# A change to a kernel

A Trainium2 kernel in raw Bass. Each change is traced through the code before it is run; then its result is given, and at the end why.

## The inputs

From the reference program:

~~~python
kernel_name = 'mk_adj_resnorm_d1_adj_r2_d5c88d'
_drawn_inputs = setup_inputs
def setup_inputs(seed: int=0):
    np.random.seed(seed)
    _w = jnp.asarray
    def _rec_inputs():
        import jax
        import jax.numpy as jnp
        _gk = jax.random.key(seed)
        x = -0.0005207 + 1.001 * jax.random.normal(jax.random.fold_in(_gk, 1), (2048, 256), jnp.float32)
        _a = jax.random.bernoulli(jax.random.fold_in(_gk, 2), 0.00390625, (2048, 2048))
        _a = jnp.logical_or(_a, jnp.swapaxes(_a, -1, -2))
        _a = jnp.logical_or(_a, jnp.eye(2048, dtype=bool))
        adj = _a.astype(jnp.int32)
        return (x, adj)
    x, adj = _rec_inputs()
    def _L0_gnn_setup():
        import jax, jax.numpy as jnp
        import numpy as np
        N = 2048
        STATE_DIM = 256
        OUTPUT_DIM = 256
        N_STEPS = 5
        W_STD = 0.02
        def _lin_params(key, out_dim, in_dim):
            W = jax.random.normal(key, (out_dim, in_dim), dtype=jnp.float32) * W_STD
            b = jnp.zeros((out_dim,), dtype=jnp.float32)
            return (W, b)
        key = jax.random.key(seed)
        ks = jax.random.split(key, 10)
        prop_state = jax.random.normal(ks[0], (N, STATE_DIM), dtype=jnp.float32)
        A = jax.random.randint(ks[1], (N, N), 0, 2, dtype=jnp.int64)
        in_W, in_b = _lin_params(ks[2], STATE_DIM, STATE_DIM)
        out_W, out_b = _lin_params(ks[3], STATE_DIM, STATE_DIM)
        r_W, r_b = _lin_params(ks[4], STATE_DIM, 3 * STATE_DIM)
        z_W, z_b = _lin_params(ks[5], STATE_DIM, 3 * STATE_DIM)
        h_W, h_b = _lin_params(ks[6], STATE_DIM, 3 * STATE_DIM)
        o1_W, o1_b = _lin_params(ks[7], STATE_DIM, STATE_DIM)
        o2_W, o2_b = _lin_params(ks[8], OUTPUT_DIM, STATE_DIM)
        return {'prop_state': prop_state, 'A': A, 'in_W': in_W, 'in_b': in_b, 'out_W': out_W, 'out_b': out_b, 'r_W': r_W, 'r_b': r_b, 'z_W': z_W, 'z_b': z_b, 'h_W': h_W, 'h_b': h_b, 'o1_W': o1_W, 'o1_b': o1_b, 'o2_W': o2_W, 'o2_b': o2_b}
    _L0_gnn_all = _L0_gnn_setup()
    _L0_gnn_in = {k: v for k, v in _L0_gnn_all.items() if k in ('in_W', 'in_b', 'out_W', 'out_b', 'r_W', 'r_b', 'z_W', 'z_b', 'h_W', 'h_b', 'o1_W', 'o1_b', 'o2_W', 'o2_b')}
    del _L0_gnn_all
    return {'x': x, 'adj': adj, 'L0_gnn_in_W': _L0_gnn_in['in_W'], 'L0_gnn_in_b': _L0_gnn_in['in_b'], 'L0_gnn_out_W': _L0_gnn_in['out_W'], 'L0_gnn_out_b': _L0_gnn_in['out_b'], 'L0_gnn_r_W': _L0_gnn_in['r_W'], 'L0_gnn_r_b': _L0_gnn_in['r_b'], 'L0_gnn_z_W': _L0_gnn_in['z_W'], 'L0_gnn_z_b': _L0_gnn_in['z_b'], 'L0_gnn_h_W': _L0_gnn_in['h_W'], 'L0_gnn_h_b': _L0_gnn_in['h_b'], 'L0_gnn_o1_W': _L0_gnn_in['o1_W'], 'L0_gnn_o1_b': _L0_gnn_in['o1_b'], 'L0_gnn_o2_W': _L0_gnn_in['o2_W'], 'L0_gnn_o2_b': _L0_gnn_in['o2_b']}
def setup_inputs(seed=0):
    import zlib
    import numpy as np
    out = dict(_drawn_inputs(seed))
    spreads = {'L0_gnn_in_b': (0.0, 0.298),
     'L0_gnn_out_b': (0.0, 0.1),
     'L0_gnn_r_b': (0.0, 2.0),
     'L0_gnn_z_b': (0.0, 2.0),
     'L0_gnn_h_b': (0.0, 0.8),
     'L0_gnn_o1_b': (0.0, 0.1),
     'L0_gnn_o2_b': (0.0, 0.1)}
    factors = {'L0_gnn_r_W': 200.0}
    for name, (base, spread) in spreads.items():
        noise = np.random.default_rng([zlib.crc32(name.encode()), seed]).standard_normal(out[name].shape)
        drawn = base * np.exp(spread * noise) if base else spread * noise
        out[name] = jnp.asarray(drawn.astype(out[name].dtype))
    for name, factor in factors.items():
        out[name] = (out[name] * factor).astype(out[name].dtype)
    return out
~~~

## The kernel

This version passes the check below. Parts that the changes do not touch are left out, as marked.

~~~python
from contextlib import ExitStack
import concourse.bass as bass
from concourse import mybir
F32 = mybir.dt.float32
F32R = mybir.dt.float32r
I32 = mybir.dt.int32
U32 = mybir.dt.uint32
U16 = mybir.dt.uint16
U8 = mybir.dt.uint8
ALU = mybir.AluOpType
ACT = mybir.ActivationFunctionType
P = 128
CW = 512
# ... lines 14 to 16 left out
def wait(eng, sem, value):
    if not isinstance(value, int) or value > 0:
        eng.wait_ge(sem, value)
def fast_path(nc, block, flag, flag_ready, y_stored, x, adj, in_W, in_b, out_W, out_b, r_W, r_b, z_W, z_b, h_W, h_b,
              o1_W, o1_b, o2_W, o2_b, out):
    N, D = x.shape
    NB, NC, DB = N // P, N // CW, D // P
    BC = CW // P
    NG = 3
    R, Z, H = range(NG)
    HI, LO = range(2)
    NP = NB // 2
    RING, STAGES = 4, 3
    LEAD = RING
# ... lines 31 to 35 left out
    S_TWO, TWO = NC * DB, DB
# ... lines 37 to 56 left out
    with ExitStack() as ctx:
        def sb(name, shape, dt=F32):
            return ctx.enter_context(nc.sbuf_tensor(name, shape, dt))
        def sem(name):
            return ctx.enter_context(nc.semaphore(name))
        ident = sb("ident", [P, P])
# ... lines 63 to 66 left out
        stateT = sb("stateT", [P, DB, N])
        fold = sb("fold", [P, 2, DB, NG, D], F32R)
        own = sb("own", [P, 2, DB, NG, D], F32R)
        t_flat = sb("t_flat", [P, 2 * 3 * CW], F32R)
# ... lines 71 to 73 left out
        degree = sb("degree", [P, N], U16)
# ... lines 75 to 80 left out
        x_raw = work[:, :, :].rearrange("p a w -> p (a w)").rearrange("p (b d) -> p b d", d=D)
# ... lines 82 to 94 left out
        above = sb("above", [P, NC * NP])
        differ = sb("differ", [P, 2 * NC])
# ... lines 97 to 110 stand in the diff
        deg_scratch = res.rearrange("p c w -> p (c w)")[:, NR + 2 * D:NR + 4 * D]
        staged = [stage[:, n] for n in range(STAGES)]
        staged.append(a8[:, 0, NB // 2:, :].bitcast(I32).rearrange("p b w -> p (b w)").rearrange("p (j w) -> p j w", j=2))
        for h in range(2):
            staged.append(a8[:, 1, h * NB // 2:(h + 1) * NB // 2, :].bitcast(I32)
# ... lines 116 to 118 left out
        IN_RES = len(staged)
        staged += [res[:, c, :].bitcast(I32).rearrange("p (j w) -> p j w", j=2) for c in range(NC - 1)]
        AGAIN = [*range(STAGES), *range(IN_RES, len(staged))]
        def slot_of(q):
            late_q = q - len(staged)
# ... lines 124 to 129 stand in the diff
        FIRST_CHECK = (LAST - 1) * (NC - 1) * 2 * DB
        flat_stage = stage[:, :, :, :].rearrange("p s a w -> p (s a w)")
# ... lines 132 to 137 left out
        SQ, NQ = 32, P // 32
# ... lines 139 to 146 left out
        bank = [ctx.enter_context(nc.psum_tensor(f"bank{i}", [P, CW], F32)) for i in range(8)]
        SQ, NQ = 32, P // 32
# ... lines 149 to 156 left out
        stage_loaded = [sem(f"f_stage_loaded{i}") for i in range(len(staged))]
        x_loaded = [sem(f"f_x_loaded{c}") for c in range(NC)]
# ... lines 159 to 161 left out
        r_loaded = [sem(f"f_r_loaded{k}") for k in range(NG)]
        w_loaded = [sem(f"f_w_loaded{g}") for g in range(1, NG)]
# ... lines 164 to 169 stand in the diff
        deg_part_ready = sem("f_deg_part_ready")
        degree_done = sem("f_degree_done")
# ... lines 172 to 181 left out
        x_turned = sem("f_x_turned")
        x_read = sem("f_x_read")
        prep_done = sem("f_prep_done")
        prep_hi = sem("f_prep_hi")
        prep_read = sem("f_prep_read")
        pair_stored = sem("f_pair_stored")
        pair_ready = sem("f_pair_ready")
# ... lines 189 to 203 left out
        turned = sem("f_turned")
# ... lines 205 to 207 left out
        o_stored = sem("f_o_stored")
# ... lines 209 to 236 left out
        y_dve = sem("f_y_dve")
# ... lines 238 to 251 stand in the diff
            return bank[(n + 8 - N_PREP % 8) % 8]
        out_v = out.rearrange("(b p) d -> p b d", p=P)
        x_v = x.rearrange("(b p) d -> p b d", p=P)
# ... lines 255 to 261 left out
        def _(sp):
            def turn_store(t, k):
                sp.wait_ge(turned, DB * (t * NC + k + 1))
                wait(sp, rows_loaded[k], 16 * NQ * NQ * t)
                sp.dma_start(turned_dram[k].rearrange("r a c m d -> (r a) (c m d)"),
                             turned_T.rearrange("p c b e d -> p (c b e d)")).then_inc(turn_stored[k], 16)
            def turn_move(t):
                k = NC - 1
                sp.wait_ge(turned, DB * NC * (t + 1))
                for n in range(NQ - 1):
                    for r in range(NQ):
                        sp.dma_start(rows[n * SQ:(n + 1) * SQ, LO, k * BC:(k + 1) * BC, :].bitcast(F32)
                                     .rearrange("a b (e r d) -> a (b e) r d", e=DB, r=NQ)[:, :, r, :],
                                     turned_T[r * SQ:(r + 1) * SQ, n].rearrange("p b e d -> p (b e) d")).then_inc(rows_loaded[k], 16)
            def turn_load(t, k):
                sp.wait_ge(turn_stored[k], 16 * (t + 1))
                if t == 0:
                    sp.wait_ge(pair_used, (NC - 1) * NP + 2 * (k + 1))
# ... lines 280 to 289 left out
            for k in range(2):
                sp.dma_start(gate_raw[R][:, :, k * D:(k + 1) * D], r_v[:, :, k * D:(k + 1) * D]).then_inc(r_loaded[k], 16)
            for n, (w, s) in enumerate(((in_W, in_loaded), (out_W, out_loaded))):
                sp.dma_start(lin_raw[:, n], w.rearrange("(b p) k -> p b k", p=P)).then_inc(s, 16)
# ... lines 294 to 317 stand in the diff
                        sp.wait_ge(x_plus, k + 1)
                        sp.dma_start(x_dram[:, k * BC:(k + 1) * BC, :], x_raw[:, k * BC:(k + 1) * BC, :]).then_inc(x_kept[k], 16)
                    if q == IN_RES - 1:
                        for n, b in ((R, r_b), (Z, z_b), (H, h_b), (NG, o1_b)):
                            sp.dma_start(bias[:, n], b.rearrange("(b p) -> p b", p=P), allow_slow_non_contiguous=True)\
                              .then_inc(b_loaded, 16)
                    if loads > 1:
                        before = slot if loads == 2 else q - len(AGAIN)
# ... lines 326 to 331 stand in the diff
            turn_store(0, 2)
            turn_load(0, 2)
            turn_move(0)
            for t in range(1, LAST):
# ... lines 336 to 339 left out
                if t == LAST - 1:
                    sp.wait_ge(squares_turned, NQ)
# ... lines 342 to 350 left out
            sp.dma_start(t_flat[:, 0:4 * DB * D].bitcast(F32), o_dram).then_inc(o_back, 16)
# ... lines 352 to 355 left out
            for a, b in zip(starts, starts[1:]):
                dve_blocks, pool_blocks = (sum(m < b for m in blocks) for blocks in (BY_DVE, BY_POOL))
                wait(sp, y_dve, dve_blocks)
                wait(sp, y_pool, pool_blocks)
# ... lines 360 to 362 left out
        def _(pool):
            nc.gpsimd.memset(ident[:, :], 0.0).then_inc(zeroed, 1)
# ... lines 365 to 377 left out
            def sum_bytes(c):
                pool.wait_ge(pair_stored, (c + 1) * NP)
                pool.wait_ge(pair_ready, IN_SUMS + 1)
                wait(pool, deg_part_ready, c)
                n = c * (len(TREE) - 1)
                for level, w in enumerate(TREE):
                    src = words[:, c, :] if level == 0 else deg_sum[:, :]
                    wait(pool, byte_sum, n)
                    add(deg_sum[:, 0:w], src[:, 0:w], src[:, w:2 * w], deg_summed if level == len(TREE) - 1 else byte_sum)
                    n += level < len(TREE) - 1
            def sum_blocks(side, some):
# ... lines 389 to 394 left out
                for n in some:
                    out_, u, v, op = steps[n]
                    if n >= 2:
                        pool.wait_ge(summed, 6 * side + n)
# ... lines 399 to 405 stand in the diff
                nc.gpsimd.tensor_tensor(xc, xc, o2_bb[:, :].unsqueeze(1).broadcast_to([P, BC, D]), ALU.add).then_inc(x_plus, 1)
# ... lines 407 to 409 left out
            pool.wait_ge(pair_ready, (NC - 1) * NP + 4)
            pool.wait_ge(pair_stored, (NC - 1) * NP + 4)
            sum_blocks(0, range(2))
            pool.wait_ge(state_new, 2 * TWO)
# ... lines 414 to 420 left out
            nc.gpsimd.tensor_tensor(hid_c[c % 2][LO][:, e, :], stateT[:, e, c * CW:(c + 1) * CW],
                                    hid_c[c % 2][HI][:, e, :].bitcast(F32), ALU.subtract).then_inc(hid_lo_pool, 1)
# ... lines 423 to 427 left out
        def _(pe):
# ... lines 429 to 432 left out
            def degrees(c):
                pe.wait_ge(deg_part_ready, c + 1)
                nc.tensor.matmul(t_bank[:, :], ones_r[:, :], deg_part[:, :], start=True, stop=True).then_inc(degree_done, 1)
            def multiply(c, p, d, tile, first, last, goes_on=False):
                for jj in range(2):
                    j = 2 * p + jj
                    for part in (HI, LO):
                        m = nc.tensor.matmul(u_bank[2 * (c % 2) + d][:, :], rows[:, part, j, d * P:(d + 1) * P], tile[:, jj, :],
                                             start=(first and jj == 0 and part == HI), stop=(last and jj == 1 and part == LO),
                                             skip_group_check=goes_on)
# ... lines 443 to 449 stand in the diff
                        pe.wait_ge(x_split, p // 2 + 1)
                    for d in range(DB):
                        last = multiply(c, p, d, ring[:, p % RING], p == 0, p == NP - 1)
                        if p == NP - 1 and d == 0:
# ... lines 454 to 462 left out
            def aggregate_pair(t, side):
                pe.wait_ge(u_lo, t * S_TWO + side * 2 * TWO)
                for n, (kind, p) in enumerate(ORDER):
                    tile = ring[:, n % RING]
                    if n in BY_ACT:
                        pe.wait_ge(pair_ready, groups(t, side, len(BY_ACT), S_PAIR + BY_ACT.index(n) + 1))
# ... lines 469 to 485 left out
                    else:
                        if side == 0:
                            pe.wait_ge(row_lo, row_count(t, (p // 2, p % 2)))
                        for d in range(DB):
# ... lines 490 to 492 left out
                            last = multiply(kind, p, d, tile, restart, p == NP - 1, kind == 0)
                            if p == NP - 1 and d == 0:
                                last.then_inc(agg_done, 1)
                    last.then_inc(pair_used, 1)
# ... lines 497 to 503 stand in the diff
                for s in range(2 * DB):
                    g, e = s // DB, s % DB
                    wait(pe, gate_read, t * S_GATE + c * GATE + s - 2)
# ... lines 507 to 512 left out
                    if s == 0:
                        pe.wait_ge(u_lo, t * S_TWO + (c + 1) * TWO)
# ... lines 515 to 517 left out
                for e in range(DB):
                    s = 2 * DB + e
                    wait(pe, gate_read, t * S_GATE + c * GATE + s - 2)
# ... lines 521 to 524 left out
                pe.wait_ge(rs_lo, t * S_TWO + (c + 1) * TWO)
                for e in range(DB):
                    own_part(g_bank[(2 * DB + e) % 3], H, e, rs_c, True).then_inc(gate_done, 1)
# ... lines 528 to 537 left out
            def step(t, first=False):
# ... lines 539 to 545 left out
                else:
                    for side in range(2):
                        aggregate_pair(t, side)
# ... lines 549 to 566 stand in the diff
                        def fold_product(k, m, first, last_one):
                            return nc.tensor.matmul(b_[:, k * D:(k + 1) * D], lin_raw[:, m // DB, m % DB, k * P:(k + 1) * P],
                                                    gate_T[g % 2][:, m, :], start=first, stop=last_one)
                        if g == R:
                            for _ in range(KEEP_WARM):
                                nc.tensor.matmul(bank[1][:, 0:P], ident[:, :], ones[:, :], start=True, stop=True)
                            for n_, loaded in enumerate((in_loaded, out_loaded)):
                                pe.wait_ge(prep_read, times_read((n_, g)))
# ... lines 575 to 578 left out
                        else:
                            for n_ in range(2):
                                pe.wait_ge(prep_read, times_read((n_, g)))
                            for k in range(DB):
# ... lines 583 to 593 stand in the diff
                        for k in range(DB):
                            for b in range(DB):
                                kk = first_block + k
                                last = nc.tensor.transpose(b_[:, (k * DB + b) * P:(k * DB + b + 1) * P],
                                                           raw[:, b, kk * P:(kk + 1) * P], ident[:, :])
# ... lines 599 to 603 left out
            def hidden(c):
                v = fin_c[c]
                for k in range(DB):
                    pe.wait_ge(fin_lo, c * DB + k + 1)
                    for e in range(DB):
                        if k == 0:
                            wait(pe, hid_act, (c - 1) * DB + e + 1)
# ... lines 611 to 614 left out
            def output(c):
# ... lines 616 to 623 left out
                for b in range(BC):
                    for k in range(DB):
                        last = three(out_bank[c][b // 2][:, b % 2 * D:(b % 2 + 1) * D],
                                     v[HI][:, k, b * P:(b + 1) * P], v[LO][:, k, b * P:(b + 1) * P],
                                     o_w[:, HI, 1, k, :], o_w[:, LO, 1, k, :], k == 0, k == DB - 1)
                    if b % 2 == 1:
                        last.then_inc(o_done, 1)
            pe.wait_ge(const_ready, 8)
            pe.wait_ge(ones_ready, 1)
# ... lines 633 to 639 stand in the diff
            for side in range(2):
                aggregate_pair(LAST, side)
# ... lines 642 to 652 left out
        def _(act):
            def high(out_, in_, s):
                nc.scalar.activation(out_, in_, ACT.Copy).then_inc(s, 1)
            def expand_staged(c, p):
                q = c * NP + p
                wait(act, pair_used, q + 1 - RING)
# ... lines 659 to 661 left out
            def cast(t, side, k):
# ... lines 663 to 668 left out
                if kind in (P6, P7, P3):
# ... lines 670 to 672 left out
                    nc.scalar.activation(ring[:, n % RING].rearrange("p j w -> p (j w)"), sums[:, 1 - side, m, h * 2 * CW:(h + 1) * 2 * CW],
                                         ACT.Identity, bias=minus[:, m // 2:m // 2 + 1]).then_inc(pair_ready, 1)
# ... lines 675 to 677 left out
            def copy_p1(t, side):
# ... lines 679 to 681 left out
                else:
                    act.wait_ge(u_lo, t * S_TWO + TWO)
                nc.scalar.activation(temp[0], u_bank[0][:, :], ACT.Copy).then_inc(p1_copied, 1)
            def u_source(c, d):
                return (u_bank[0][:, :], temp[0], gates[:, H, 0, :], gates[:, H, 1, :])[2 * (c % 2) + d]
            def split_u(t, c, d, first):
                if first and d == 0 or (c % 2, d) == (0, 0):
                    act.wait_ge(agg_done, t * NC + c + 1)
                elif first:
                    act.wait_ge(pair_used, (c + 1) * NP)
                else:
                    act.wait_ge(mixed, groups(t, c // 2, 6, C12 + 2 * (c % 2) + d - 1))
                wait(act, u_used, t * NC + c)
                high(u_c[:, HI, d, :], u_bank[2 * (c % 2) + d][:, :] if first else u_source(c, d), u_hi)
# ... lines 696 to 701 stand in the diff
                k = NC - 1
                act.wait_ge(turned, DB * NC * (t + 1))
                for n in range(NQ - 1, NQ):
                    for r in some:
                        act.dma_start(rows[n * SQ:(n + 1) * SQ, LO, k * BC:(k + 1) * BC, :].bitcast(F32)
                                      .rearrange("a b (e r d) -> a (b e) r d", e=DB, r=NQ)[:, :, r, :],
                                      turned_T[r * SQ:(r + 1) * SQ, n].rearrange("p b e d -> p (b e) d")).then_inc(rows_loaded[k], 16)
            def row_high(t, k, h):
                if k in ADDED:
                    act.wait_ge(t_raw, (t - 1) * 4 + ADDED.index(k) + 1)
                    if k == T2 and isinstance(t, int) and t == 1:
                        act.wait_ge(o_stored, 16)
# ... lines 714 to 718 left out
                elif k == "b11":
                    act.wait_ge(rows_loaded[0], 16 * NQ * NQ * t)
                    high(rows[:, HI, 0:BC, 0:P], rows[:, LO, 0:BC, 0:P].bitcast(F32), row_hi)
                else:
                    act.wait_ge(rows_loaded[k], 16 * NQ * NQ * t)
# ... lines 724 to 730 left out
            def rs_high(t, c, e):
                wait(act, gate_done, t * S_GATE + c * GATE)
                act.wait_ge(rs_ready, t * S_TWO + c * TWO + e + 1)
                high(rs_c[:, HI, e, :], tmp[:, e, :], rs_hi)
            def gate_chunk(t, c, first, last):
                if first and c < NC - 1:
                    degree_part(c)
                if first and c == 0:
                    act.wait_ge(b_loaded, 16 * (NG + 1))
                if c == NC - 1 or c == 1 and not first:
                    return gate_chunk_two(t, c, first, last)
                for s in range(GATE):
                    if (c, s) == (NC - 2, 2 * DB - 1) and not last:
                        row_high(t + 1, T1, 0)
                        row_high(t + 1, T2, 0)
# ... lines 746 to 751 stand in the diff
                        final_split(FINAL_AT[c, s])
# ... lines 753 to 764 left out
            def gate_chunk_two(t, c, first, last):
# ... lines 766 to 795 left out
                gate(t, c, 3)
# ... lines 797 to 805 stand in the diff
            def final_high(c, e):
                act.wait_ge(state_new, LAST * S_TWO + c * TWO + e + 1)
                high(fin_c[c][HI][:, e, :], stateT[:, e, c * CW:(c + 1) * CW], fin_hi)
# ... lines 809 to 811 left out
            def hidden_tanh(c, e):
                act.wait_ge(hid_done, c * DB + e + 1)
                nc.scalar.activation(stateT[:, e, c * CW:(c + 1) * CW], u_bank[e][:, :], ACT.Tanh,
                                     bias=bias[:, NG, e:e + 1]).then_inc(hid_act, 1)
            def hidden_high(c, e):
                act.wait_ge(hid_act, c * DB + e + 1)
                wait(act, o_done, (c - 1) * (BC // 2))
# ... lines 819 to 848 left out
            def step(t, first=False, last=False):
# ... lines 850 to 859 stand in the diff
                    for c in range(NC):
# ... lines 861 to 863 left out
                else:
                    for side in range(2):
                        aggregate_pair(t, side)
                        for c in range(2 * side, 2 * side + 2):
# ... lines 868 to 875 stand in the diff
                        if what == "x":
                            x_high(m)
                        elif what == "turned":
                            turned_x(m)
                        else:
                            expand_staged(0, m)
            def x_high(m):
                act.wait_ge(x_loaded[m], 16)
# ... lines 884 to 890 stand in the diff
            with act.Fori(1, LAST) as t:
# ... lines 892 to 920 left out
        def _(dve):
            def low(out_, in_, hi_, s):
                nc.vector.tensor_tensor(out_, in_, hi_.bitcast(F32), ALU.subtract).then_inc(s, 1)
# ... lines 924 to 932 left out
            def mix(t, side, what):
# ... lines 934 to 943 left out
                    dve.wait_ge(p1_copied, groups(t, side, 1, 1))
# ... lines 945 to 950 stand in the diff
                    dve.wait_ge(rows_loaded[0], 16 * NQ * NQ * t)
                    if t == 1:
                        dve.wait_ge(deg_part_ready, NC)
                else:
                    if k == T2:
                        dve.wait_ge(rows_loaded[1], 16 * NQ * NQ * t)
# ... lines 957 to 961 left out
                raw = lambda b, d: rows[:, LO, b:b + BC, d * P:(d + 1) * P].bitcast(F32)
                first_, second = (s.rearrange("p (b d) -> p b d", b=BC) for s in temp)
                out_, a, b = {T1: (first_, raw(0, 1), raw(0, 0)), T2: (second, raw(BC, 1), first_),
                              T4: (first_, raw(BC, 0), second), T3: (second, second, raw(0, 0))}[k]
                nc.vector.tensor_tensor(out_, a, b, ALU.subtract).then_inc(t_raw, 1)
            def store_pair(c, p):
                q = c * NP + p
                slot, loads = slot_of(q)
# ... lines 970 to 975 stand in the diff
                nc.vector.tensor_scalar(a8[:, c, 2 * p:2 * p + 2, :], staged[slot].bitcast(U32), 1.0, 0.0,
                                        ALU.mult, ALU.max, accum_out=above[:, q:q + 1]).then_inc(pair_stored, 1)
            def pack(i):
# ... lines 979 to 987 left out
                wait(dve, packed, i)
# ... lines 989 to 994 left out
            def check(n):
                if n == 0:
                    dve.wait_ge(squares_moved, 16 * NQ * NQ)
                wait(dve, check_read, n)
# ... lines 999 to 1003 left out
            def split_u(t, c, d):
                dve.wait_ge(u_hi, t * S_TWO + c * TWO + d + 1)
                source = u_bank[2 * (c % 2) + d][:, :] if t == 0 or (c % 2, d) == (0, 0) else (temp[0], gates[:, H, 0, :], gates[:, H, 1, :])[2 * (c % 2) + d - 1]
                low(u_c[:, LO, d, :], source, u_c[:, HI, d, :], u_lo)
            def split_state(t, c, e):
                dve.wait_ge(st_hi, t * S_TWO + c * TWO + e + 1)
# ... lines 1010 to 1044 left out
            def rs(t, c, e):
# ... lines 1046 to 1048 left out
                if c == NC - 1 or c == 1 and t > 0:
                    dve.wait_ge(state_new, t * S_TWO + (c - 1) * TWO + e + 1)
                nc.vector.tensor_tensor(tmp[:, e, :], gates[:, R, e, :], stateT[:, e, c * CW:(c + 1) * CW],
                                        ALU.mult).then_inc(rs_ready, 1)
            def rs_low(t, c, e):
                dve.wait_ge(rs_hi, t * S_TWO + c * TWO + e + 1)
                low(rs_c[:, LO, e, :], tmp[:, e, :], rs_c[:, HI, e, :], rs_lo)
            def update(t, c, between=None, first_gate=None):
                old = [stateT[:, e, c * CW:(c + 1) * CW] for e in range(DB)]
                n = 2 * (t * S_TWO + c * TWO)
                for e in range(DB):
                    dve.wait_ge(gate_act, t * S_GATE + c * GATE + H * DB + e + 1)
                    nc.vector.tensor_tensor(tmp[:, e, :], gates[:, H, e, :], old[e], ALU.subtract).then_inc(chain, 1)
                if first_gate:
                    first_gate()
                for e in range(DB):
                    dve.wait_ge(chain, n + e + 1)
                    nc.vector.tensor_tensor(tmp[:, e, :], tmp[:, e, :], gates[:, Z, e, :], ALU.mult).then_inc(chain, 1)
# ... lines 1067 to 1071 left out
            def turn_state(t, k):
                n = 2 * (t * S_TWO + k * TWO)
                for e in range(DB):
                    dve.wait_ge(chain, n + 2 * DB)
                    dve.wait_ge(state_new, t * S_TWO + k * TWO + e + 1)
                    nc.vector.transpose(turned_T[:, :, :, e, :].rearrange("p c b d -> p b c d"),
                                        stateT[:, e, k * CW:(k + 1) * CW].rearrange("p (b c d) -> p b c d", b=BC, c=NQ)).then_inc(turned, 1)
            ROWS_AT = {(2, 2): [("add", T1), ("add", T2)], (2, 3): [("low", ROWS[0]), ("low", ROWS[1]), ("add", T4), ("add", T3)],
                       (3, 3): [("low", op) for op in ROWS[2:7]]}
            def gate_chunk(t, c, first, last):
# ... lines 1082 to 1086 left out
                def final(s):
                    if last and (c, s) == (NC - 1, 2):
                        split_hidden(1)
                    if last and (c, s) in FINAL_AT:
                        final_split(FINAL_AT[c, s])
# ... lines 1092 to 1097 stand in the diff
                        if what == "add":
                            t_add(t + 1, k)
                        else:
                            row_low(t + 1, *k)
                if first:
                    dve.wait_ge(degree_done, c + 1)
                    nc.vector.tensor_copy(degree[:, c * CW:(c + 1) * CW], t_bank[:, :]).then_inc(degree_read, 1)
# ... lines 1105 to 1163 left out
            def test_symmetry(t, n):
                i = (t - 1) * (NC - 1) * 2 * DB + n
# ... lines 1166 to 1171 stand in the diff
                elif 0 <= i - FIRST_CHECK < NPK * NC:
                    check(i - FIRST_CHECK)
# ... lines 1174 to 1215 left out
            def step(t, first=False, last=False):
# ... lines 1217 to 1224 stand in the diff
                    aggregate(t, 1)
# ... lines 1226 to 1229 left out
                else:
                    for side in range(2):
                        aggregate_pair(t, side)
                        for c in range(2 * side, 2 * side + 2):
                            gate_chunk(t, c, first, last)
                            if last and c == NPK - 1:
# ... lines 1236 to 1243 stand in the diff
                        dve.wait_ge(prep_done, n + 1)
                        nc.vector.tensor_copy(gate_T[g % 2][:, kind * DB:(kind + 1) * DB, :].rearrange("p k d -> p (k d)"),
                                              prep_bank(n)[:, :]).then_inc(prep_read, 1)
                    for what, m in DVE_AHEAD.get((kind, g), ()):
# ... lines 1248 to 1251 left out
            def x_low(m):
                dve.wait_ge(x_hi, m + 1)
                low(rows[:, LO, m * BC:(m + 1) * BC, :], x_raw[:, m * BC:(m + 1) * BC, :],
                    rows[:, HI, m * BC:(m + 1) * BC, :], x_split)
            def degree_weight(g):
# ... lines 1257 to 1263 left out
                for e in range(DB):
                    wait(dve, deg_w_ready, g * DB + e)
# ... lines 1266 to 1360 left out
def general_path(nc, block, flag, flag_ready, fast_stored, fast_stores, x, adj, in_W, in_b, out_W, out_b, r_W, r_b, z_W, z_b, h_W, h_b,
                 o1_W, o1_b, o2_W, o2_b, out):
    N, D = x.shape
    NB = N // P
    NC = N // CW
    DB = D // P
    BC = CW // P
    NG = 3
    KB = NG * DB
    R, Z, H = range(NG)
    with ExitStack() as ctx:
        def sb(name, shape, dt=F32):
            return ctx.enter_context(nc.sbuf_tensor("g_" + name, shape, dt))
        def pb(name, shape, dt=F32):
            return ctx.enter_context(nc.psum_tensor("g_" + name, shape, dt))
        def sem(name):
            return ctx.enter_context(nc.semaphore("g_" + name))
        a_dram = nc.dram_tensor("a_dram", [N, N], F32, kind="Internal").ap()
        at_dram = nc.dram_tensor("at_dram", [N, N], F32, kind="Internal").ap()
        ident = sb("ident", [P, P])
        xb = sb("xb", [P, NB, D])
        stateT = sb("stateT", [P, DB, N])
        lin_raw = sb("lin_raw", [P, 4, DB, D])
        lin_T = sb("lin_T", [P, 4, DB, D])
        gate_raw = sb("gate_raw", [P, DB, NG * D])
# ... lines 1386 to 1403 left out
        bank = [pb(f"bank{i}", [P, CW]) for i in range(8)]
# ... lines 1405 to 1438 left out
        x_v = x.rearrange("(b p) d -> p b d", p=P)
# ... lines 1440 to 1715 left out
~~~

## The check

Each version is built for the chip and then run in the instruction-level simulator with its race detector on. The run must end, and the outputs must be finite and agree with the reference within bounds. A version can fail by a data race, a semaphore race, a deadlock, NaN or inf, wrong values, a read of memory that it has not written, or a refusal by the build. The simulator fills memory that was never written with NaN and refuses most reads of bytes that still belong to an earlier tile.

## Change 1, to the kernel above

~~~diff
--- before.py
+++ after.py
@@ -97,14 +97,15 @@
         odd = sb("odd", [P, 3])
         o_w = t_flat[:, 0:4 * DB * D].rearrange("p (a n k d) -> p a n k d", a=2, n=2, k=DB)
         t_rows = t_flat[:, :].rearrange("p (a n w) -> p a n w", a=2, n=3)
-        deg_part = t_flat[:, 0:CW]
+        deg_part = t_flat[:, 4 * DB * D:4 * DB * D + CW]
         res = sums[:, :, :, :].rearrange("p s k w -> p (s k w)").bitcast(F32).rearrange("p (c w) -> p c w", c=NC - 1)
         temp = [deg_sum[:, 0:CW].bitcast(F32), deg_sum[:, CW:2 * CW].bitcast(F32)]
         late = a8[:, 2:4, :, :].rearrange("p c b w -> p (c b w)").bitcast(F32)
         NR = DB * NG * D
         early = stateT[:, :, :].rearrange("p d n -> p (d n)")
         gate_raw = [g.rearrange("p (b k) -> p b k", b=DB) for g in (late[:, 0:NR], late[:, NR:2 * NR], res.rearrange("p c w -> p (c w)")[:, 0:NR])]
-        o_raw = late[:, 2 * NR:2 * NR + 2 * DB * D].rearrange("p (n b k) -> p n b k", n=2, b=DB)
+        o_squares = late[:, 2 * NR:2 * NR + 2 * DB * D].rearrange("p (n w) -> p n w", n=2)
+        o_T = late[:, 2 * NR - 2 * DB * D:2 * NR].rearrange("p (n w) -> p n w", n=2)
         gate_T = [g.rearrange("p (m d) -> p m d", d=D) for g in (early[:, 0:2 * DB * D], degree[:, :].bitcast(F32))]
         lin_raw = early[:, 2 * DB * D:4 * DB * D].rearrange("p (n b k) -> p n b k", n=2, b=DB)
         lin_bb = res.rearrange("p c w -> p (c w)")[:, NR:NR + 2 * D].rearrange("p (n d) -> p n d", n=2)
@@ -124,6 +125,7 @@
             return (q, 1) if late_q < 0 else (AGAIN[late_q % len(AGAIN)], late_q // len(AGAIN) + 2)
         def last_in(slot):
             return max(q for q in range(NC * NP) if slot_of(q)[0] == slot)
+        x_spare = {1: stateT[:, :, 3 * CW:4 * CW], 2: stateT[:, :, 3 * CW:4 * CW], 3: staged[0].bitcast(F32)}
         PACK = 8
         NPK = NB // PACK
         N_PACKS = 2 * NPK * (PACK - 1)
@@ -164,6 +166,11 @@
         in_loaded = sem("f_in_loaded")
         out_loaded = sem("f_out_loaded")
         o_loaded = sem("f_o_loaded")
+        o_turned = sem("f_o_turned")
+        o_hi = sem("f_o_hi")
+        o_split = sem("f_o_split")
+        x_squares = [sem(f"f_x_squares{c}") for c in range(NC)]
+        x_moved = sem("f_x_moved")
         byte_sum = sem("f_byte_sum")
         deg_summed = sem("f_deg_summed")
         deg_w_ready = sem("f_deg_w_ready")
@@ -238,14 +245,13 @@
         y_pool = sem("f_y_pool")
         y_act = sem("f_y_act")
         std_ready = sem("f_std_ready")
-        N_PREP = NG * 4 + 2
+        N_PREP = NG * 4
         PREP = [(0, R), (1, R), ("fold", R), (0, Z), (1, Z), ("own", Z), ("own", R), (0, H), (1, H), ("own", H),
-                ("fold", Z), ("o", 0), ("o", 1), ("fold", H)]
-        SPLIT = [item for item in PREP if item[0] in ("own", "fold", "o")]
-        ACT_AHEAD = {("own", H): [("x", 0)], ("o", 1): [("x", 1), ("x", 2)],
-                     ("fold", H): [("turned", 0), ("pair", 0), ("turned", 1), ("pair", 1)]}
-        DVE_AHEAD = {("own", H): [("degree", R)], ("fold", Z): [("degree", Z)],
-                     ("o", 1): [("x", 0), ("degree", H)], ("fold", H): [("x", 1), ("x", 2)]}
+                ("fold", Z), ("fold", H)]
+        SPLIT = [item for item in PREP if item[0] in ("own", "fold")]
+        ACT_AHEAD = {("own", H): [("x", 0)],
+                     ("fold", Z): [("x", 1), ("pair", 0), ("pair", 1)], ("fold", H): [("turned", 0), ("turned", 1)]}
+        DVE_AHEAD = {("own", H): [("x", 0), ("degree", R)], ("fold", Z): [("degree", Z), ("x", 1), ("degree", H)]}
         def times_read(item):
             return PREP.index(item) + 1
         def prep_bank(n):
@@ -294,24 +300,43 @@
             sp.dma_start(gate_raw[Z], z_W.rearrange("(b p) k -> p b k", p=P)).then_inc(w_loaded[0], 16)
             sp.dma_start(gate_raw[R][:, :, 2 * D:], r_v[:, :, 2 * D:]).then_inc(r_loaded[2], 16)
             sp.dma_start(gate_raw[H], h_W.rearrange("(b p) k -> p b k", p=P)).then_inc(w_loaded[1], 16)
-            for n, w in enumerate((o1_W, o2_W)):
-                sp.dma_start(o_raw[:, n], w.rearrange("(b p) k -> p b k", p=P)).then_inc(o_loaded, 16)
             for n, b in enumerate((in_b, out_b)):
                 sp.dma_start(lin_bb[:, n], b.partition_broadcast(P)).then_inc(io_b_loaded, 16)
-            for c in range(NC):
-                sp.dma_start(x_raw[:, c * BC:(c + 1) * BC, :], x_v[:, c * BC:(c + 1) * BC, :]).then_inc(x_loaded[c], 16)
+            def o_load():
+                for n, w in enumerate((o1_W, o2_W)):
+                    for q in range(NQ):
+                        for k in range(DB):
+                            sp.dma_start(o_squares[q * SQ:(q + 1) * SQ, n, k * D:(k + 1) * D].rearrange("a (i c) -> a i c", c=SQ),
+                                         w[:, k * P + q * SQ:k * P + (q + 1) * SQ].rearrange("(i a) c -> a i c", a=SQ)).then_inc(o_loaded, 16)
+            def x_load(c, spare):
+                for q in range(NQ):
+                    for e in range(DB):
+                        sp.dma_start(spare[q * SQ:(q + 1) * SQ, e, :].rearrange("a (i c) -> a i c", c=SQ),
+                                     x[c * CW:(c + 1) * CW, e * P + q * SQ:e * P + (q + 1) * SQ].rearrange("(i a) c -> a i c", a=SQ))\
+                          .then_inc(x_squares[c], 16)
             for c in range(NC):
                 for p in range(NP):
                     q = c * NP + p
+                    if q < NP and q % 2 == 0:
+                        k = q // 2
+                        sp.dma_start(x_raw[:, k * BC:(k + 1) * BC, :], x_v[:, k * BC:(k + 1) * BC, :]).then_inc(x_loaded[k], 16)
                     if (c, p) == (NC - 1, NP // 2):
                         turn_store(0, 0)
+                    if (c, p) == (2, 1):
+                        o_load()
+                    if (c, p) == (2, 2):
+                        sp.wait_ge(prep_read, times_read(("fold", H)))
+                        x_load(1, x_spare[1])
+                    if (c, p) == (NC - 1, 2):
+                        sp.wait_ge(x_moved, DB)
+                        x_load(2, x_spare[2])
                     slot, loads = slot_of(q)
                     if q == IN_RES:
                         sp.wait_ge(deg_w_ready, NG * DB)
                         sp.wait_ge(prep_read, times_read(("own", NG - 1)))
                         sp.dma_start(o2_bb, o2_b.partition_broadcast(P)).then_inc(o2_b_loaded, 16)
-                    if q == IN_RES + 2:
-                        sp.wait_ge(prep_read, times_read(("o", 1)))
+                    if (c, p) == (NC - 1, 0):
+                        sp.wait_ge(o_split, 2)
                         sp.dma_start(o_dram, t_flat[:, 0:4 * DB * D].bitcast(F32)).then_inc(o_stored, 16)
                     if 2 * NP <= q < 2 * NP + NC:
                         k = q - 2 * NP
@@ -326,6 +351,9 @@
                         sp.wait_ge(pair_ready, before + 1)
                         sp.wait_ge(pair_stored, before + 1)
                     sp.dma_start(staged[slot], adj_v[:, 2 * p:2 * p + 2, c * CW:(c + 1) * CW]).then_inc(stage_loaded[slot], 16)
+            sp.wait_ge(pair_ready, last_in(0) + 1)
+            sp.wait_ge(pair_stored, last_in(0) + 1)
+            x_load(3, x_spare[3])
             turn_store(0, 1)
             for k in range(2):
                 turn_load(0, k)
@@ -399,7 +427,7 @@
                     nc.gpsimd.tensor_tensor(out_, u, v, op).then_inc(summed, 1)
             pool.wait_ge(o2_b_loaded, 16)
             pool.wait_ge(x_hi, NC)
-            pool.wait_ge(x_read, NC * DB)
+            pool.wait_ge(x_read, DB)
             pool.wait_ge(x_split, NC)
             for c in range(NC):
                 xc = x_raw[:, c * BC:(c + 1) * BC, :]
@@ -443,7 +471,9 @@
                 return m
             def aggregate(t, c):
                 wait(pe, u_lo, (c - 1) * TWO)
-                pe.wait_ge(x_read, min(NC * DB, (c + 1) * TWO))
+                pe.wait_ge(prep_read, times_read(("own", Z)) if c == 0 else N_PREP)
+                if c == 1:
+                    pe.wait_ge(x_read, DB)
                 for p in range(NP):
                     pe.wait_ge(pair_ready, c * NP + p + 1)
                     if c == 0:
@@ -497,7 +527,7 @@
             def gate_chunk(t, c, first=False, last_step=False):
                 if first:
                     if c == 0:
-                        pe.wait_ge(x_read, NC * DB)
+                        pe.wait_ge(prep_read, N_PREP)
                     if c < NC - 1:
                         degrees(c)
                 pe.wait_ge(st_lo, t * S_TWO + (c + 1) * TWO)
@@ -549,18 +579,17 @@
                         for c in range(2 * side, 2 * side + 2):
                             gate_chunk(t, c)
             def turn_x():
-                for c in range(NC):
-                    pe.wait_ge(x_loaded[c], 16)
-                    for d in range(DB):
-                        m = c * DB + d
-                        pe.wait_ge(prep_read, times_read(PREP[N_PREP + m - 8]))
-                        for b in range(BC):
-                            last = nc.tensor.transpose(bank[m][:, b * P:(b + 1) * P],
-                                                       x_raw[:, c * BC + b, d * P:(d + 1) * P], ident[:, :])
-                        last.then_inc(x_turned, 1)
+                pe.wait_ge(x_loaded[0], 16)
+                pe.wait_ge(prep_read, times_read((0, H)))
+                for d in range(DB):
+                    for b in range(BC):
+                        last = nc.tensor.transpose(bank[DB + d][:, b * P:(b + 1) * P], x_raw[:, b, d * P:(d + 1) * P], ident[:, :])
+                    last.then_inc(x_turned, 1)
             def prepare():
                 for n, (kind, g) in enumerate(PREP):
                     b_ = prep_bank(n)
+                    if (kind, g) == ("fold", H):
+                        turn_x()
                     if n >= 8:
                         pe.wait_ge(prep_read, times_read(PREP[n - 8]))
                     if kind == "fold":
@@ -583,11 +612,9 @@
                                 for m in range(2 * DB):
                                     last = fold_product(k, m, m == 0, m == 2 * DB - 1)
                     else:
-                        raw = o_raw[:, g] if kind == "o" else gate_raw[g]
-                        first_block = {0: 0, 1: DB, "own": 2 * DB, "o": 0}[kind]
-                        if kind == "o":
-                            pe.wait_ge(o_loaded, 32)
-                        elif g == R:
+                        raw = gate_raw[g]
+                        first_block = {0: 0, 1: DB, "own": 2 * DB}[kind]
+                        if g == R:
                             pe.wait_ge(r_loaded[first_block // DB], 16)
                         else:
                             pe.wait_ge(w_loaded[g - 1], 16)
@@ -633,7 +660,6 @@
             for _ in range(WARM_UP):
                 nc.tensor.matmul(bank[1][:, 0:P], ident[:, :], ones[:, :], start=True, stop=True)
             prepare()
-            turn_x()
             step(0, first=True)
             with pe.Fori(1, LAST) as t:
                 step(t)
@@ -696,6 +722,8 @@
             def split_state(t, c, e):
                 if not (isinstance(t, int) and t == 0):
                     act.wait_ge(state_new, (t - 1) * S_TWO + c * TWO + e + 1)
+                elif c > 0:
+                    act.wait_ge(x_moved, (c - 1) * DB + e + 1)
                 wait(act, gate_done, t * S_GATE + (c - 1) * GATE + 2 * DB)
                 high(st_c[:, HI, e, :], stateT[:, e, c * CW:(c + 1) * CW], st_hi)
             def turn_move(t, some):
@@ -746,6 +774,8 @@
                     gate(t, c, s)
                     if first and (c, s) == (NC - 2, 0):
                         degree_part(NC - 1)
+                    if first and c == 0 and s in (2, 3):
+                        o_high(s - 2)
                     if s < DB:
                         rs_high(t, c, s)
                     if last and (c, s) in FINAL_AT:
@@ -797,9 +827,10 @@
                 next_cast()
                 gate(t, c, 4)
                 gate(t, c, 5)
+            def o_high(n):
+                act.wait_ge(o_turned, n + 1)
+                high(o_w[:, HI, n].rearrange("p k d -> p (k d)"), o_T[:, n], o_hi)
             def degree_part(c):
-                if c == 0:
-                    act.wait_ge(o_stored, 16)
                 act.wait_ge(deg_summed, c + 1)
                 wait(act, degree_done, c)
                 high(deg_part[:, :], deg_sum[:, 0:TREE[-1]].bitcast(U8), deg_part_ready)
@@ -850,10 +881,9 @@
                 if first:
                     for p in range(DB, NP):
                         expand_staged(0, p)
-                        turned_x(p)
-                        if p == DB:
-                            x_high(NC - 1)
-                    act.wait_ge(x_read, NC * DB)
+                        if p % 2 == 0 and p < NP - 2:
+                            x_high(p // 2 + 1)
+                    act.wait_ge(x_read, DB)
                     for p in range(LEAD):
                         expand_staged(1, p)
                     aggregate(t, 1)
@@ -868,8 +898,8 @@
                             gate_chunk(t, c, first, last)
             def prepare():
                 for n, (kind, g) in enumerate(PREP):
-                    if kind in ("own", "fold", "o"):
-                        dst = o_w[:, HI, g] if kind == "o" else (own if kind == "own" else fold)[:, HI, :, g, :]
+                    if kind in ("own", "fold"):
+                        dst = (own if kind == "own" else fold)[:, HI, :, g, :]
                         act.wait_ge(prep_done, n + 1)
                         high(dst, prep_bank(n)[:, :].rearrange("p (k d) -> p k d", d=D), prep_hi)
                     for what, m in ACT_AHEAD.get((kind, g), ()):
@@ -884,7 +914,7 @@
                 high(rows[:, HI, m * BC:(m + 1) * BC, :], x_raw[:, m * BC:(m + 1) * BC, :], x_hi)
             def turned_x(m):
                 act.wait_ge(x_turned, m + 1)
-                nc.scalar.activation(stateT[:, m % DB, m // DB * CW:(m // DB + 1) * CW], bank[m][:, :], ACT.Copy)\
+                nc.scalar.activation(stateT[:, m % DB, m // DB * CW:(m // DB + 1) * CW], bank[DB + m][:, :], ACT.Copy)\
                   .then_inc(x_read, 1)
             prepare()
             step(0, first=True)
@@ -945,6 +975,20 @@
                 else:
                     dve.wait_ge(mixed, groups(t, side, 6, what - 1))
                 nc.vector.tensor_tensor(b, u_bank[bank_][:, :], a, ALU.add).then_inc(mixed, 1)
+            def o_turn(n):
+                if n == 0:
+                    dve.wait_ge(o_loaded, 16 * 2 * NQ * DB)
+                nc.vector.transpose(o_T[:, n], o_squares[:, n]).then_inc(o_turned, 1)
+            def o_low(n):
+                dve.wait_ge(o_hi, n + 1)
+                low(o_w[:, LO, n].rearrange("p k d -> p (k d)"), o_T[:, n], o_w[:, HI, n].rearrange("p k d -> p (k d)"), o_split)
+            def x_turn(c):
+                dve.wait_ge(x_squares[c], 16 * NQ * DB)
+                wait(dve, x_moved, (c - 1) * DB)
+                for e in range(DB):
+                    nc.vector.transpose(stateT[:, e, c * CW:(c + 1) * CW], x_spare[c][:, e, :]).then_inc(x_moved, 1)
+            MOVED_AT = {(0, 1): [(o_turn, 0), (o_turn, 1)], (0, 3): [(o_low, 0)], (0, 4): [(o_low, 1)], (0, 5): [(x_turn, 1)],
+                        (1, 5): [(x_turn, 2)], (2, 1): [(x_turn, 3)]}
             def t_add(t, k):
                 if k == T1:
                     dve.wait_ge(u_lo, t * S_TWO - TWO)
@@ -970,6 +1014,8 @@
                 dve.wait_ge(stage_loaded[slot], 16 * loads)
                 if q == 2 * NP:
                     dve.wait_ge(x_plus, NC)
+                if q == 3 * NP:
+                    dve.wait_ge(o_split, 2)
                 if q in (NP // 2, NP):
                     dve.wait_ge(pair_ready, (IN_CHUNK_0 if q < NP else IN_CHUNK_1) + 1)
                     dve.wait_ge(pair_stored, (IN_CHUNK_0 if q < NP else IN_CHUNK_1) + 1)
@@ -1092,6 +1138,8 @@
                     if last and (c, s) == (NC - 1, 0):
                         split_hidden(0)
                 def next_rows(n):
+                    for move, m in MOVED_AT.get((c, n), ()) if first else ():
+                        move(m)
                     if last or (c, n) not in ROWS_AT:
                         return
                     for what, k in ROWS_AT[c, n]:
@@ -1166,6 +1214,7 @@
                 if 0 <= i < N_PACKS:
                     if i == 0:
                         dve.wait_ge(pair_stored, S_PAIR)
+                        dve.wait_ge(x_moved, (NC - 1) * DB)
                     pack(i)
                 elif 0 <= i - N_PACKS < 2 * NQ and (i - N_PACKS) % 2 == 1:
                     turn_squares((i - N_PACKS) // 2)
@@ -1217,8 +1266,8 @@
                 if first:
                     for p in range(NP):
                         store_pair(0, p)
-                        if p == LEAD - 1:
-                            x_low(NC - 1)
+                        if p in (1, 3):
+                            x_low(2 + p // 2)
                     for p in range(LEAD):
                         store_pair(1, p)
                     dve.wait_ge(deg_w_ready, NG * DB)
@@ -1236,8 +1285,8 @@
                                 odd_count()
             def prepare():
                 for n, (kind, g) in enumerate(PREP):
-                    if kind in ("own", "fold", "o"):
-                        dst = o_w[:, :, g] if kind == "o" else (own if kind == "own" else fold)[:, :, :, g, :]
+                    if kind in ("own", "fold"):
+                        dst = (own if kind == "own" else fold)[:, :, :, g, :]
                         dve.wait_ge(prep_hi, SPLIT.index((kind, g)) + 1)
                         low(dst[:, LO], prep_bank(n)[:, :].rearrange("p (k d) -> p k d", d=D), dst[:, HI], prep_read)
                     else:
~~~

### Trace

1. The hunks, in order.
- `deg_part` moves from `t_flat[:, 0:512]` to `[2048:2560]`. `o_raw` is replaced by `o_squares` (`late[3072:4096]`) and `o_T` (`late[2048:3072]`).
- `x_spare` names stateT chunk 3 for c=1 and c=2, and `staged[0]` for c=3.
- Eight semaphores are added. N_PREP falls from 14 to 12, and the AHEAD lists change.
- SP: the x loads interleave with the pairs; `o_load` and `x_load` are new; `o_dram` is stored at q=24.
- Pool waits for `x_read` DB.
- PE: new waits, and `turn_x` covers chunk 0 only, in banks 2 and 3.
- ACT: `split_state` waits for `x_moved`; `o_high` is new; the `o_stored` wait in `degree_part` is gone.
- DVE: `o_turn`, `o_low`, `x_turn` and MOVED_AT are new, with guards at q=24 and at pack 0.

2. Banks. `prep_bank(n)` is now bank[(n+4)%8]. Items 0 to 11 take banks 4,5,6,7,0,1,2,3,4,5,6,7. Does `turn_x` hit an unread bank? It writes banks 2 and 3, which items 6 and 7 used, and waits `times_read((0, H))` = 8, so both were read. Fold H follows in bank 7, whose item 3 has been read. KEEP_WARM writes bank 1 at item 2, before item 5, both on PE.

3. First aggregation. The removed waits (`x_read` 2, then 4, with bank[m]) show that chunk 0 uses banks 0 and 1 and chunk 1 uses banks 2 and 3. Chunk 0 now waits `prep_read` 6, covering items 4 and 5. Chunk 1 waits `prep_read` 12 and `x_read` 2, covering ACT's copies out of banks 2 and 3. The gates wait for 12, covering banks 4 to 7. All are closed.

4. stateT aliasing. `gate_T[0]` is early[0:1024] and `lin_raw` early[1024:2048]. `turned_x(0)` writes early[0:512], while fold H reads `gate_T[0]`. PE transposes earlier, but ACT copies only after fold H's `prep_done` 12, so the copy follows the reads. `x_load(1)` overwrites [1536:2048], part of `lin_raw`, and SP first waits `times_read(("fold", H))` = 12.

5. Early x traffic. ACT does x_high 0 and 1 in prepare, 2 after p=2, and 3 after p=4 (p=6 is excluded): four in all. DVE does x_low 0 and 1, then 2 after p=1 and 3 after p=3. Could x_low(3) deadlock? It needs `expand_staged(0,4)`, hence `pair_used` 1; PE's pair 0 needs only `x_split` 1. `x_loaded[3]` is issued at the head of q=6, before any slot wait there. No cycle appears.

6. Layout of the o weights. The DMA puts w[i*32+a, k*128+q*32+c] at partition q*32+a, column k*256+i*32+c. The 32x32 block transpose, as the Trainium skill's VectorE page describes it, gives partition q*32+c, column k*256+i*32+a. That is w[d, k*128+p], the same as the old TensorE result. There are 2*4*2 = 16 DMAs, matching the wait of 256.

7. Layout of x. Source x[c*512+i*32+a, e*128+q*32+col] ends at stateT[q*32+col, e, c*512+i*32+a], which is correct. There are 8 DMAs per chunk, wait 128. `staged[0]` is [P, 2, 512], as `[:, e, :]` needs. The runs are 32 contiguous floats.

8. Bytes of a8[:, 3]. `o_T` overlays `gate_raw[Z]`, read by PE up to own Z (counted by `prep_read`) and by the degree weights (DVE waits `deg_w_ready` before aggregating). `store_pair(3, 0)` overwrites `o_squares` and `o_T`, and now waits `o_split` 2, incremented by the lows that read `o_T` last. Closed.

9. `o_high` and `o_low`. ACT at s=2 waits `o_turned` 1, produced at DVE point (0,1) from DMAs alone. `o_low(0)` at point 3 needs s=2's `o_high`, and `o_low(1)` at point 4 needs s=3's. The `o_dram` store waits `o_split` 2, which implies both highs.

10. SP cycle check. `o_load` stands at q=17. The q=24 wait needs DVE point (0,4), and the q=26 wait needs `x_moved` 2 from (0,5). Would DVE need pairs 24 to 27 before chunk 0's gates end? The driver lines are left out. The old `turn_store(0, 0)` before q=28 already needed chunk 0's update, and the four lead pairs of chunk 3 belong to chunk 1's gates. That fits, but is not printed.

11. Rotation of the spares. `x_load(2)` overwrites stateT chunk 3 after `x_moved` 2, when `x_turn(1)` has read it. `x_turn(3)` writes chunk 3 after `x_moved` 4, when `x_turn(2)` has read it. `x_load(3)` takes slot 0 after that slot's last pair was both expanded and stored. `pack(0)` waits `x_moved` 6.

12. Readers of the moved chunks. ACT's `split_state(0, c, e)` waits `x_moved` (c-1)*2+e+1: 1,2 then 3,4 then 5,6. DVE's low follows `st_hi`. Does ACT ask for chunk 1 before DVE can reach (0,5)? The calls of `split_state` and `next_rows(5)` are left out. This placement stays open and no printed line shows a cycle.

13. `t_flat`. `deg_part` is disjoint from `o_w` (0:2048) and ends at 2560 of 3072, so dropping its `o_stored` wait does not expose `o_w` to it. `t_rows` part 1, slot 1 is 2048:2560. The row writes of step 1 begin at (2,3). Which slot T1 and T2 take is left out. `row_high` waits `o_stored` at T2, which fits T2 being the first row op in `t_flat`, with its low in another slot and the later lows at (3,3), after DVE waits `degree_done` 4.

14. Pool's add into `x_raw`. PE now reads only chunk 0 of it, finished before `x_read` 2; ACT's and DVE's reads are covered by `x_hi` 4 and `x_split` 4. `x_load` reads DRAM x, so the addition of the bias cannot reach stateT.

15. Weighing. No printed line shows a fault. The riskiest access is the overwrite of a8[:, 3] by `store_pair` and of stateT chunk 3 by `x_load`, closed by `dve.wait_ge(o_split, 2)` and `sp.wait_ge(x_moved, DB)`. What remains possible is a cycle through the unseen placement in step 12, or a `t_flat` overlap in step 13. The forecast is that it passes.

Verdict before the run: it passes the check (chance of passing: 72 in 100).

### Result

The version passed the check. It also gave the right result on a Trainium2 chip.

## Why change 1 passed

A near version failed with a data race:

~~~text
RaceCondition: Single-core race (core 0)
WRITE(stateT) without proper synchronization with prior op READ(stateT) which is PE instruction #70, but this WRITE is only synchronized with PE instructions through #61.
Prior Instruction I-742 :  PE Matmult out=[dt.float32@bank7_set+256:[[512, 128], [1, 256]]] in=[dt.float32@stateT_set:[[4096, 128], [1, 256]], dt.float32@stateT_set+1152:[[4096, 128], [1, 128]]] start_tensor_calc=True stop_tensor_calc=False tile_size=(128, 128) tile_position=(0, 0) 
[cut]
~~~

From that version to this one:

~~~diff
--- before.py
+++ after.py
@@ -251,5 +251,5 @@
         SPLIT = [item for item in PREP if item[0] in ("own", "fold")]
         ACT_AHEAD = {("own", H): [("x", 0)],
-                     ("fold", Z): [("turned", 0), ("turned", 1), ("x", 1), ("pair", 0), ("pair", 1)]}
+                     ("fold", Z): [("x", 1), ("pair", 0), ("pair", 1)], ("fold", H): [("turned", 0), ("turned", 1)]}
         DVE_AHEAD = {("own", H): [("x", 0), ("degree", R)], ("fold", Z): [("degree", Z), ("x", 1), ("degree", H)]}
         def times_read(item):
@@ -472,6 +472,7 @@
             def aggregate(t, c):
                 wait(pe, u_lo, (c - 1) * TWO)
-                pe.wait_ge(x_read, DB)
                 pe.wait_ge(prep_read, times_read(("own", Z)) if c == 0 else N_PREP)
+                if c == 1:
+                    pe.wait_ge(x_read, DB)
                 for p in range(NP):
                     pe.wait_ge(pair_ready, c * NP + p + 1)
@@ -580,8 +581,8 @@
             def turn_x():
                 pe.wait_ge(x_loaded[0], 16)
-                pe.wait_ge(prep_read, times_read(("own", Z)))
+                pe.wait_ge(prep_read, times_read((0, H)))
                 for d in range(DB):
                     for b in range(BC):
-                        last = nc.tensor.transpose(bank[d][:, b * P:(b + 1) * P], x_raw[:, b, d * P:(d + 1) * P], ident[:, :])
+                        last = nc.tensor.transpose(bank[DB + d][:, b * P:(b + 1) * P], x_raw[:, b, d * P:(d + 1) * P], ident[:, :])
                     last.then_inc(x_turned, 1)
             def prepare():
@@ -914,5 +915,5 @@
             def turned_x(m):
                 act.wait_ge(x_turned, m + 1)
-                nc.scalar.activation(stateT[:, m % DB, m // DB * CW:(m // DB + 1) * CW], bank[m][:, :], ACT.Copy)\
+                nc.scalar.activation(stateT[:, m % DB, m // DB * CW:(m // DB + 1) * CW], bank[DB + m][:, :], ACT.Copy)\
                   .then_inc(x_read, 1)
             prepare()
~~~

The place where it could most easily have broken is the double use of `stateT` during preparation. `gate_T[0]` is `early[:, 0:1024]`, and `turned_x(0)` writes floats 0 to 511 of the same tensor. The last fold, `("fold", H)`, uses `gate_T[g % 2]` with g = 2, so PE still reads that range.

PE issues `turn_x()` just before that fold. `x_turned` therefore orders ACT only after the transposes, not after the fold's matmuls. The passing version lists the two copies under `("fold", H)` in `ACT_AHEAD`. ACT reaches them after `act.wait_ge(prep_done, n + 1)` with n = 11, so `prep_done` is 12 and the fold has ended.

The near version listed them under `("fold", Z)`, where the same line gives only 11. Its message names the reader, PE #70: output `bank7_set+256`, inputs at `stateT_set` offsets 0 and 1152. Fold H is item 11 in bank (11 + 4) % 8 = 7. Offset 1152 is `lin_raw` with m = 0, k = 1, and offset 0 is `gate_T[0]`, m = 0. The unnamed write is likely `turned_x(0)`, ordered with PE only through #61.

The rule, from the message, is that a write needs an ordering after every earlier read of those bytes. The bank hunks follow the delay: chunk 0 uses banks 0 and 1, so the later copies read banks 2 and 3.

The trace in hindsight. The forecast was right. Step 4 decided it: it placed ACT's copy after `prep_done` 12, which is exactly what the near version lacked.

Step 5 is false in "PE's pair 0 needs only `x_split` 1": the printed code also waits `pair_ready` 1 and `prep_read` 6. No cycle follows.

Step 8 is false in "`store_pair(3, 0)` overwrites `o_squares` and `o_T`": that pair covers 1024 bytes, `late[2048:2304]`, part of `o_T`. `o_squares` is first reached at pair 4 of chunk 3. The guard at q = 24 covers both.

Steps 10, 12 and 13 rested on left-out lines. The passing run settles them for the simulator, with no cycle and no `t_flat` race reported; the separate chip run gave right values.

To carry over. When a copy into a buffer that doubles as scratch is moved among preparation steps, check that its wait counts the last scratch reader, not merely the producer of the copy's source.
